# Windowed attention in the transformer layers: scores and value products moved to half-height row tiles of the PE array, with new K and V layouts and a new head order

A Trainium2 kernel in raw Bass, reviewed for correctness before it was run.

## The reference

~~~python
import numpy as np
import jax
import jax.numpy as jnp
def _softmax(x, axis=-1):
    return jax.nn.softmax(x, axis=axis)
def _gelu(x):
    return jax.nn.gelu(x, approximate=True)
def _silu(x):
    return jax.nn.silu(x)
def _sigmoid(x):
    return jax.nn.sigmoid(x)
def _layernorm(x, axis=-1, eps=1e-05):
    m = jnp.mean(x, axis=axis, keepdims=True)
    v = jnp.var(x, axis=axis, keepdims=True)
    return (x - m) / jnp.sqrt(v + eps)
def _scatter_add(tgt, idx, src, axis=0):
    return tgt.at[idx].add(src)
def _segment_sum(src, seg, n):
    return jax.ops.segment_sum(src, seg, n)
kernel_name = 'mk_sandwich_d1_jaxref_r8_123417'
def setup_inputs(seed: int=0):
    np.random.seed(seed)
    _w = jnp.asarray
    def _L0_attn_setup():
        import jax, jax.numpy as jnp
        import numpy as np
        EPS = 1e-08
        def rms_norm_multihead(x, weight):
            x32 = x.astype(jnp.float32)
            normed = x32 * jax.lax.rsqrt(jnp.mean(x32 * x32, axis=-1, keepdims=True) + EPS)
            return normed.astype(x.dtype) * weight
        key = jax.random.key(seed)
        k0, k1, k2 = jax.random.split(key, 3)
        B, L, D, H = (2, 128, 128, 16)
        d = D // H
        X = jax.random.normal(k0, (B, L, D), dtype=jnp.float32)
        Wq = jax.random.normal(k1, (D, D), dtype=jnp.float32) * 0.02
        Wv = jax.random.normal(k2, (D, D), dtype=jnp.float32) * 0.02
        q_norm_w = jnp.ones((H, d), dtype=jnp.float32)
        v_norm_w = jnp.ones((H, d), dtype=jnp.float32)
        return {'X': X, 'Wq': Wq, 'Wv': Wv, 'q_norm_w': q_norm_w, 'v_norm_w': v_norm_w}
    _L0_attn_in = _L0_attn_setup()
    def _L0_ffn_setup():
        import jax, jax.numpy as jnp
        import numpy as np
        DIM = 128
        DEPTH = 6
        HEADS = 16
        DIM_HEAD = 64
        WINDOW = 32
        INNER = HEADS * DIM_HEAD
        DIM_INNER = int(DIM * 4 * 2 / 3)
        QK_SCALE = 8.0
        def shift_tokens(t):
            a, s = jnp.split(t, 2, -1)
            s = jnp.pad(s, ((0, 0), (1, 0), (0, 0)))[:, :-1]
            return jnp.concatenate([a, s], -1)
        def l2norm(t):
            return t / jnp.maximum(jnp.linalg.norm(t, axis=-1, keepdims=True), 1e-12)
        def rotate_half(x):
            x1, x2 = jnp.split(x, 2, -1)
            return jnp.concatenate([-x2, x1], -1)
        def rotary_tables(n):
            half = jnp.arange(0, DIM_HEAD, 2, dtype=jnp.float32)
            inv_freq = 1.0 / 10000.0 ** (half / DIM_HEAD)
            t = jnp.arange(n, dtype=jnp.float32)
            freqs = t[:, None] * inv_freq[None, :]
            freqs = jnp.concatenate([freqs, freqs], -1)
            base_scale = (half + 0.4 * DIM_HEAD) / (1.4 * DIM_HEAD)
            power = (t - n // 2) / (WINDOW // 2)
            scale = base_scale[None, :] ** power[:, None]
            scale = jnp.concatenate([scale, scale], -1)
            return (freqs, scale)
        def local_attention(q, k, v):
            b, h, n, d = q.shape
            w = WINDOW
            nw = n // w
            bq = q.reshape(b, h, nw, w, d)
            bk = k.reshape(b, h, nw, w, d)
            bv = v.reshape(b, h, nw, w, d)
            def look(t):
                p = jnp.pad(t, ((0, 0), (0, 0), (1, 0), (0, 0), (0, 0)))
                return jnp.concatenate([p[:, :, :nw], p[:, :, 1:]], axis=3)
            bk2, bv2 = (look(bk), look(bv))
            seq = jnp.arange(n).reshape(nw, w)
            seq_p = jnp.pad(seq, ((1, 0), (0, 0)), constant_values=-1)
            jt = jnp.concatenate([seq_p[:nw], seq_p[1:]], axis=1)
            it = seq[:, :, None]
            jb = jt[:, None, :]
            mask = (it < jb) | (it > jb + w) | (jb == -1)
            sim = jnp.einsum('bhwie,bhwje->bhwij', bq, bk2) * QK_SCALE
            sim = jnp.where(mask, -jnp.finfo(sim.dtype).max, sim)
            attn = jax.nn.softmax(sim, -1)
            out = jnp.einsum('bhwij,bhwje->bhwie', attn, bv2)
            return out.reshape(b, h, n, d)
        def attn_layer(x, Wqkv, qs, ksc, Wo):
            b, n, _ = x.shape
            qkv = x @ Wqkv
            q, k, v = jnp.split(qkv, 3, -1)
            sh = lambda t: t.reshape(b, n, HEADS, DIM_HEAD).transpose(0, 2, 1, 3)
            q, k, v = (sh(q), sh(k), sh(v))
            q = l2norm(q) * qs
            k = l2norm(k) * ksc
            freqs, scale = rotary_tables(n)
            cos, sin = (jnp.cos(freqs), jnp.sin(freqs))
            q = q * cos * scale + rotate_half(q) * sin * scale
            inv = 1.0 / scale
            k = k * cos * inv + rotate_half(k) * sin * inv
            out = local_attention(q, k, v)
            out = out.transpose(0, 2, 1, 3).reshape(b, n, INNER)
            return out @ Wo
        def ffn_layer(x, g, bln, W1, b1, W2, b2):
            mu = x.mean(-1, keepdims=True)
            var = ((x - mu) ** 2).mean(-1, keepdims=True)
            xn = (x - mu) / jnp.sqrt(var + 1e-05) * g + bln
            hg = xn @ W1 + b1
            a, gate = jnp.split(hg, 2, -1)
            return a * jax.nn.gelu(gate, approximate=False) @ W2 + b2
        key = jax.random.key(seed)
        ks = jax.random.split(key, 8)
        B, N = (2, 256)
        init = lambda k, shape: jax.random.normal(k, shape, jnp.float32) * 0.02
        return {'x': jax.random.normal(ks[0], (B, N, DIM), jnp.float32), 'Wqkv': init(ks[1], (DEPTH, DIM, 3 * INNER)), 'q_scale': jnp.ones((DEPTH, DIM_HEAD), jnp.float32), 'k_scale': jnp.ones((DEPTH, DIM_HEAD), jnp.float32), 'Wo': init(ks[2], (DEPTH, INNER, DIM)), 'ln_g': jnp.ones((DEPTH, DIM), jnp.float32), 'ln_b': jnp.zeros((DEPTH, DIM), jnp.float32), 'W1': init(ks[3], (DEPTH, DIM, 2 * DIM_INNER)), 'b1': jnp.zeros((DEPTH, 2 * DIM_INNER), jnp.float32), 'W2': init(ks[4], (DEPTH, DIM_INNER, DIM)), 'b2': jnp.zeros((DEPTH, DIM), jnp.float32)}
    _L0_ffn_in = _L0_ffn_setup()
    _d = {'L0_attn_X': _L0_attn_in['X'], 'L0_attn_Wq': _L0_attn_in['Wq'], 'L0_attn_Wv': _L0_attn_in['Wv'], 'L0_attn_q_norm_w': _L0_attn_in['q_norm_w'], 'L0_attn_v_norm_w': _L0_attn_in['v_norm_w'], 'L0_ffn_Wqkv': _L0_ffn_in['Wqkv'], 'L0_ffn_q_scale': _L0_ffn_in['q_scale'], 'L0_ffn_k_scale': _L0_ffn_in['k_scale'], 'L0_ffn_Wo': _L0_ffn_in['Wo'], 'L0_ffn_ln_g': _L0_ffn_in['ln_g'], 'L0_ffn_ln_b': _L0_ffn_in['ln_b'], 'L0_ffn_W1': _L0_ffn_in['W1'], 'L0_ffn_b1': _L0_ffn_in['b1'], 'L0_ffn_W2': _L0_ffn_in['W2'], 'L0_ffn_b2': _L0_ffn_in['b2']}
    _x0 = _d['L0_attn_X']
    _d['L0_attn_X'] = jax.random.normal(jax.random.fold_in(jax.random.key(seed), 1), (2, 1024, 128), dtype=_x0.dtype)
    del _x0
    return _d
def reference(L0_attn_X, L0_attn_Wq, L0_attn_Wv, L0_attn_q_norm_w, L0_attn_v_norm_w, L0_ffn_Wqkv, L0_ffn_q_scale, L0_ffn_k_scale, L0_ffn_Wo, L0_ffn_ln_g, L0_ffn_ln_b, L0_ffn_W1, L0_ffn_b1, L0_ffn_W2, L0_ffn_b2):
    def _L0_attn_ref(X, Wq, Wv, q_norm_w, v_norm_w):
        import jax, jax.numpy as jnp
        import numpy as np
        EPS = 1e-08
        def rms_norm_multihead(x, weight):
            x32 = x.astype(jnp.float32)
            normed = x32 * jax.lax.rsqrt(jnp.mean(x32 * x32, axis=-1, keepdims=True) + EPS)
            return normed.astype(x.dtype) * weight
        B, L, D = X.shape
        H, d = q_norm_w.shape
        K = X.reshape(B, L, H, d)
        Q = rms_norm_multihead((X @ Wq.T).reshape(B, L, H, d), q_norm_w)
        V = rms_norm_multihead((X @ Wv.T).reshape(B, L, H, d), v_norm_w)
        W = jnp.cumsum(jnp.einsum('blhd,blhe->blhde', K, V), axis=1)
        out = jnp.einsum('blhd,blhde->blhe', Q, W).reshape(B, L, D)
        return out
    def _L0_ffn_ref(x, Wqkv, q_scale, k_scale, Wo, ln_g, ln_b, W1, b1, W2, b2):
        import jax, jax.numpy as jnp
        import numpy as np
        DIM = 128
        DEPTH = 6
        HEADS = 16
        DIM_HEAD = 64
        WINDOW = 32
        INNER = HEADS * DIM_HEAD
        DIM_INNER = int(DIM * 4 * 2 / 3)
        QK_SCALE = 8.0
        def shift_tokens(t):
            a, s = jnp.split(t, 2, -1)
            s = jnp.pad(s, ((0, 0), (1, 0), (0, 0)))[:, :-1]
            return jnp.concatenate([a, s], -1)
        def l2norm(t):
            return t / jnp.maximum(jnp.linalg.norm(t, axis=-1, keepdims=True), 1e-12)
        def rotate_half(x):
            x1, x2 = jnp.split(x, 2, -1)
            return jnp.concatenate([-x2, x1], -1)
        def rotary_tables(n):
            half = jnp.arange(0, DIM_HEAD, 2, dtype=jnp.float32)
            inv_freq = 1.0 / 10000.0 ** (half / DIM_HEAD)
            t = jnp.arange(n, dtype=jnp.float32)
            freqs = t[:, None] * inv_freq[None, :]
            freqs = jnp.concatenate([freqs, freqs], -1)
            base_scale = (half + 0.4 * DIM_HEAD) / (1.4 * DIM_HEAD)
            power = (t - n // 2) / (WINDOW // 2)
            scale = base_scale[None, :] ** power[:, None]
            scale = jnp.concatenate([scale, scale], -1)
            return (freqs, scale)
        def local_attention(q, k, v):
            b, h, n, d = q.shape
            w = WINDOW
            nw = n // w
            bq = q.reshape(b, h, nw, w, d)
            bk = k.reshape(b, h, nw, w, d)
            bv = v.reshape(b, h, nw, w, d)
            def look(t):
                p = jnp.pad(t, ((0, 0), (0, 0), (1, 0), (0, 0), (0, 0)))
                return jnp.concatenate([p[:, :, :nw], p[:, :, 1:]], axis=3)
            bk2, bv2 = (look(bk), look(bv))
            seq = jnp.arange(n).reshape(nw, w)
            seq_p = jnp.pad(seq, ((1, 0), (0, 0)), constant_values=-1)
            jt = jnp.concatenate([seq_p[:nw], seq_p[1:]], axis=1)
            it = seq[:, :, None]
            jb = jt[:, None, :]
            mask = (it < jb) | (it > jb + w) | (jb == -1)
            sim = jnp.einsum('bhwie,bhwje->bhwij', bq, bk2) * QK_SCALE
            sim = jnp.where(mask, -jnp.finfo(sim.dtype).max, sim)
            attn = jax.nn.softmax(sim, -1)
            out = jnp.einsum('bhwij,bhwje->bhwie', attn, bv2)
            return out.reshape(b, h, n, d)
        def attn_layer(x, Wqkv, qs, ksc, Wo):
            b, n, _ = x.shape
            qkv = x @ Wqkv
            q, k, v = jnp.split(qkv, 3, -1)
            sh = lambda t: t.reshape(b, n, HEADS, DIM_HEAD).transpose(0, 2, 1, 3)
            q, k, v = (sh(q), sh(k), sh(v))
            q = l2norm(q) * qs
            k = l2norm(k) * ksc
            freqs, scale = rotary_tables(n)
            cos, sin = (jnp.cos(freqs), jnp.sin(freqs))
            q = q * cos * scale + rotate_half(q) * sin * scale
            inv = 1.0 / scale
            k = k * cos * inv + rotate_half(k) * sin * inv
            out = local_attention(q, k, v)
            out = out.transpose(0, 2, 1, 3).reshape(b, n, INNER)
            return out @ Wo
        def ffn_layer(x, g, bln, W1, b1, W2, b2):
            mu = x.mean(-1, keepdims=True)
            var = ((x - mu) ** 2).mean(-1, keepdims=True)
            xn = (x - mu) / jnp.sqrt(var + 1e-05) * g + bln
            hg = xn @ W1 + b1
            a, gate = jnp.split(hg, 2, -1)
            return a * jax.nn.gelu(gate, approximate=False) @ W2 + b2
        for i in range(DEPTH):
            x = attn_layer(shift_tokens(x), Wqkv[i], q_scale[i], k_scale[i], Wo[i]) + x
            x = ffn_layer(shift_tokens(x), ln_g[i], ln_b[i], W1[i], b1[i], W2[i], b2[i]) + x
        return x
    x = L0_attn_X
    x = x + _layernorm(_L0_attn_ref(_layernorm(x, axis=-1), L0_attn_Wq, L0_attn_Wv, L0_attn_q_norm_w, L0_attn_v_norm_w), axis=-1)
    x = x + _layernorm(_L0_ffn_ref(_layernorm(x, axis=-1), L0_ffn_Wqkv, L0_ffn_q_scale, L0_ffn_k_scale, L0_ffn_Wo, L0_ffn_ln_g, L0_ffn_ln_b, L0_ffn_W1, L0_ffn_b1, L0_ffn_W2, L0_ffn_b2), axis=-1)
    return x
_drawn_inputs = setup_inputs
def setup_inputs(seed=0):
    import zlib
    import numpy as np
    out = dict(_drawn_inputs(seed))
    spreads = {'L0_attn_q_norm_w': (1.0, 0.2),
     'L0_attn_v_norm_w': (1.0, 0.2),
     'L0_ffn_q_scale': (1.0, 0.6),
     'L0_ffn_k_scale': (1.0, 0.6),
     'L0_ffn_ln_g': (1.0, 0.6),
     'L0_ffn_ln_b': (0.0, 0.8),
     'L0_ffn_b1': (0.0, 0.8),
     'L0_ffn_b2': (0.0, 0.346)}
    factors = {'L0_ffn_W1': 4.488, 'L0_ffn_W2': 4.424}
    for name, (base, spread) in spreads.items():
        noise = np.random.default_rng([zlib.crc32(name.encode()), seed]).standard_normal(out[name].shape)
        drawn = base * np.exp(spread * noise) if base else spread * noise
        out[name] = jnp.asarray(drawn.astype(out[name].dtype))
    for name, factor in factors.items():
        out[name] = (out[name] * factor).astype(out[name].dtype)
    return out
~~~

## The kernel before

This version passed the check below.

Parts that the change does not touch are left out, as marked.

~~~python
from contextlib import ExitStack
import concourse.bass as bass
from concourse import mybir
ALU = mybir.AluOpType
ACT = mybir.ActivationFunctionType
AX = mybir.AxisListType
F32 = mybir.dt.float32
I32 = mybir.dt.int32
P = 128
LAYERS = 6
BATCH, SEQ = 2, 1024
BPB = SEQ // P
NB = BATCH * BPB
PARTS = 4
PB = NB // PARTS
STEPS = LAYERS * NB
HEADS, DH = 16, 64
INNER = HEADS * DH
FT = INNER // P
WIN = 32
NW = P // WIN
FF = 341
FFT = [(0, 128), (128, 128), (256, FF - 256)]
LH, LD = 16, 8
LG = 4
LGH = LH // LG
SPREADS = 16 * 2 * (NW + 1)
MASKED = -4e37
SCORE_SCALE = 8.0
ROOTS = 2 * HEADS + 1
NEWTON = 3
ROOT_OPS = 3 + 3 * NEWTON
GUESS = float(0x5f3759df - 2 ** 22 - 2 ** 30)
# ... lines 34 to 38 left out
def build(nc, x_in, wqv_in, lin_w_in, wqkv_in, scales_in, wo_in, w1_in, b1_in, w2_in, cols_in,
          square_in, head_in, head_cols_in, window_in, rope_in, out):
    with ExitStack() as ctx:
        def sb(name, shape, stack=ctx):
            return stack.enter_context(nc.sbuf_tensor(name, shape, F32))
        def sem(name, stack=ctx):
            return stack.enter_context(nc.semaphore(name))
# ... lines 46 to 55 left out
class Weights:
    def __init__(self, nc, ctx, wqkv_in, scales_in, wo_in, w1_in, b1_in, w2_in, cols_in, window_in, rope_in):
        def sb(name, shape):
            return ctx.enter_context(nc.sbuf_tensor(name, shape, F32))
        def sem(name):
            return ctx.enter_context(nc.semaphore(name))
# ... lines 62 to 75 left out
    def load_tables(self, sp):
# ... lines 77 to 80 left out
        for t, (at, rows) in enumerate(FFT):
            sp.dma_start(self.b1[0:rows, t, :], self.b1_in[at:at + rows, :]).then_inc(self.tables_loaded, 16)
    def load_wqkv(self, sp, layer):
        sp.dma_start(self.wqkv[:, bass.ds(layer % 2, 1), :], self.wqkv_in[bass.ds(layer, 1), :, :]
# ... lines 85 to 95 left out
class Norm:
    def __init__(self, nc, ctx, tag, eps):
        self.eps = eps
        def sb(name, shape):
            return ctx.enter_context(nc.sbuf_tensor(f"{tag}_{name}", shape, F32))
        def sem(name):
            return ctx.enter_context(nc.semaphore(f"{tag}_{name}"))
# ... lines 103 to 106 left out
        self.inverted, self.done = sem("inverted"), sem("done")
    def vector(self, dve, k, src, dst, ready):
        def center(q):
            at, mean = PARTS * k + q + 1, self.mean[:, q * PB:(q + 1) * PB]
            ready(q)
            dve.tensor_reduce(mean, src(q), AX.X, ALU.add).then_inc(self.summed, 1)
            dve.wait_ge(self.summed, at)
            dve.tensor_scalar(mean, mean, 1.0 / P, None, ALU.mult).then_inc(self.meaned, 1)
            dve.wait_ge(self.meaned, at)
            dve.tensor_tensor(dst(q), src(q), bcast(mean, 2, P), ALU.subtract).then_inc(self.centered, 1)
        def sum_squares(q):
            dve.wait_ge(self.squared, PARTS * k + q + 1)
            dve.tensor_reduce(self.var[:, q * PB:(q + 1) * PB], self.sq[:, q * PB:(q + 1) * PB, :], AX.X, ALU.add)\
               .then_inc(self.varsum, 1)
        def scale(q):
            at, rstd = PARTS * k + q + 1, self.rstd[:, q * PB:(q + 1) * PB]
            dve.wait_ge(self.rooted, at)
            dve.reciprocal(rstd, self.std[:, q * PB:(q + 1) * PB]).then_inc(self.inverted, 1)
            dve.wait_ge(self.inverted, at)
            dve.tensor_tensor(dst(q), dst(q), bcast(rstd, 2, P), ALU.mult).then_inc(self.done, 1)
        for i in range(PARTS + 2):
            if i < PARTS:
# ... lines 129 to 131 left out
            if i >= 2:
                scale(i - 2)
    def scalar(self, act, k, dst, rooted=None):
        for i in range(PARTS + 1):
            if i < PARTS:
                act.wait_ge(self.centered, PARTS * k + i + 1)
                act.activation(self.sq[:, i * PB:(i + 1) * PB, :], dst(i), ACT.Square).then_inc(self.squared, 1)
            if i >= 1:
                part = slice((i - 1) * PB, i * PB)
# ... lines 141 to 145 left out
def linear_attention(nc, x_in, wqv_in, lin_w_in, square_in, head_in, head_cols_in, weights,
# ... lines 147 to 149 left out
    with ExitStack() as ctx:
        def sb(name, shape):
            return ctx.enter_context(nc.sbuf_tensor(name, shape, F32))
        def sem(name):
            return ctx.enter_context(nc.semaphore(name))
# ... lines 155 to 179 left out
        ps = ctx.enter_context(nc.psum_tensor("ps_lin", [P, 4096], F32))
# ... lines 181 to 199 left out
        block = ctx.enter_context(nc.Block())
        def part(tile):
            return lambda q: tile[:, q * PB:(q + 1) * PB, :]
        def bank(q):
# ... lines 204 to 237 left out
        def _(pe):
# ... lines 239 to 265 left out
            def score(n, u):
                pe.wait_ge(k_staged, n + 1)
                pe.wait_ge(heads_cut, n + 1)
                for g in range(LG):
# ... lines 270 to 272 left out
                    pe.matmul(psa[:, g * 512:(g + 1) * 512], k_feat[group, u, :], q_heads[group, u, :, :],
                              start=True, stop=True).then_inc(scored, 1)
            def turn_back(n):
                pe.wait_ge(oT_copied, n + 1)
# ... lines 277 to 312 left out
        def _(act):
            act.wait_ge(eps_set, 2)
            def stage_q(n, u):
                act.activation(q_feat[:, u, :], qT[:, bass.ds(n * P, P)], ACT.Copy).then_inc(q_staged, 1)
            def stage_k(n, u):
                act.activation(k_feat[:, u, :], xnT[:, bass.ds(n * P, P)], ACT.Copy).then_inc(k_staged, 1)
            def stage_v(n, u):
                act.activation(k_tok[:, u, :], xn[:, bass.ds(n, 1), :].rearrange("p a d -> p (a d)"), ACT.Copy)
                act.activation(v_tok[:, u, :], qv[:, bass.ds(n, 1), P:2 * P].rearrange("p a d -> p (a d)"),
                               ACT.Copy).then_inc(v_staged, 1)
            def copy_back(n):
                act.wait_ge(out_turned, n + 1)
                act.activation(o[:, bass.ds(n, 1), :].rearrange("p a d -> p (a d)"), ps_turn, ACT.Copy)\
                   .then_inc(out_copied, 1)
            def step(n, u):
# ... lines 328 to 334 left out
                act.wait_ge(out_done, n + 1)
                act.activation(oT[:, :], ps_out, ACT.Copy).then_inc(oT_copied, 1)
                if has_block(n + 2):
                    act.wait_ge(state_done, n + 1)
                    stage_v(n + 2, u)
            def copy_keys(q):
                act.wait_ge(keysT_done, q + 1)
                act.activation(xnT[:, bank(q)], psa[:, bank(q)], ACT.Copy).then_inc(keysT_copied, 1)
            norm.scalar(act, 0, part(xn), rooted=lambda q: copy_keys(q - 1) if q else None)
            copy_keys(PARTS - 1)
# ... lines 345 to 356 left out
            for q in range(PARTS):
                act.wait_ge(qsT_done, q + 1)
                act.activation(qT[:, bank(q)], psa[:, bank(q)], ACT.Copy).then_inc(qsT_copied, 1)
                if q == 0:
                    act.wait_ge(qsT_copied, 1)
# ... lines 362 to 377 left out
        def _(dve):
            norm.vector(dve, 0, part(x), part(xn), lambda q: dve.wait_ge(x_loaded[q], 16))
            for i in range(PARTS + 1):
                if i < PARTS:
                    dve.wait_ge(qv_squared, i + 1)
                    dve.tensor_reduce(qvss[:, i % 2, :], qvsq[:, i % 2, :, :].rearrange("p n (h d) -> p (n h) d", d=LD),
                                      AX.X, ALU.add).then_inc(qv_summed, 1)
                if i >= 1:
                    q, u = i - 1, (i - 1) % 2
# ... lines 387 to 406 left out
            for b in range(BATCH):
# ... lines 408 to 424 left out
                for n in range(base + BPB - 2, base + BPB):
                    step(n, n % 2)
            norm.vector(dve, 1, part(o), part(o), lambda q: dve.wait_ge(out_copied, PB * (q + 1)))
            norm.vector(dve, 2, part(x1), part(o), lambda q: dve.wait_ge(x1_summed, q + 1))
        @block.gpsimd
        def _(pool):
# ... lines 431 to 433 left out
            for q in range(PARTS):
                pool.wait_ge(qv_scaled, q + 1)
                pool.tensor_tensor(part(qv)(q), part(qv)(q), bcast(lin_w[:, :], 1, PB), ALU.mult)\
                    .then_inc(qv_weighted, 1)
            def cut_values(n, u):
# ... lines 439 to 455 left out
            for q in range(PARTS):
                pool.wait_ge(norm.done, PARTS + q + 1)
                pool.tensor_tensor(part(x1)(q), part(x)(q), part(o)(q), ALU.add).then_inc(x1_summed, 1)
def layers(nc, weights, xT, ident, mean_w, eps):
    with ExitStack() as ctx:
        def sb(name, shape):
            return ctx.enter_context(nc.sbuf_tensor(name, shape, F32))
        def sem(name):
            return ctx.enter_context(nc.semaphore(name))
        def psum(name):
            return ctx.enter_context(nc.psum_tensor(name, [P, 1024], F32))
        wqkv, wo, w1, w2, b1, cols = weights.wqkv, weights.wo, weights.w1, weights.w2, weights.b1, weights.cols
        window, rope, scales = weights.window, weights.rope, weights.scales
        table = sb("table", [P, 2, 4, DH])
        xs1 = sb("xs1", [P, 2, P + 1])
        carry1 = sb("carry1", [P, BPB + 1])
        squares = sb("squares", [P, 2, INNER])
        ss = sb("ss", [P, 2, HEADS])
        minus_half = sb("minus_half", [P, ROOTS])
        root_t = sb("root_t", [P, ROOTS])
        root = sb("root", [P, ROOTS])
        warm = sb("warm", [P, 1])
        warm_exp = sb("warm_exp", [P, 1])
        rot = sb("rot", [P, 2, 2, HEADS, 2, DH // 2])
        rot_sin = sb("rot_sin", [P, 2, HEADS, 2, DH // 2])
        qT = sb("qT", [P, FT, P])
        kT = sb("kT", [P, 2, FT, 2, WIN + P])
        vtok = sb("vtok", [P, 2, 2, FT, DH])
        vwin = sb("vwin", [P, NW, 2, FT, DH])
        sm = sb("sm", [P, HEADS, 2 * WIN])
        rowmax = sb("rowmax", [P, HEADS])
        probs = sb("probs", [P, HEADS, 2 * WIN])
        rowsum = sb("rowsum", [P, HEADS])
        rinv = sb("rinv", [P, HEADS])
        pT = sb("pT", [P, FT, P])
        attn = sb("attn", [P, HEADS, DH])
        attnT = sb("attnT", [P, FT, P])
        xs2 = sb("xs2", [P, P + 1])
        carry2 = sb("carry2", [P, BPB + 1])
        xc = sb("xc", [P, P])
        xcsq = sb("xcsq", [P, P])
        xhat = sb("xhat", [P, P])
        xn2 = sb("xn2", [P, P])
        gate = sb("gate", [P, 3, P])
        hid = sb("hid", [P, 3, P])
        r0, r1, r2, pm = psum("r0"), psum("r1"), psum("r2"), psum("pm")
        names = (
            "v_spread "
            "q_proj k_proj v_proj qT_done kT_done scores_done pT_done vwin_free attnT_done wo_done "
            "mean_done var_done rstd_spread up_done down_done "
            "staged1 carried1 qT_copied kT_copied k_carried q_squared k_squared v_copied exped pT_copied attnT_copied "
            "xc_squared gelued warmed warmed_exp "
            "cleared tabled q_turned k_turned q_summed k_summed refined "
            "masked maxed summed inverted normed residual1 shifted2 carried2 centered hatted "
            "xn2_ready gated x_ready "
            "cleared_pool max_taken q_folded k_folded q_added q_scaled k_added k_scaled"
        ).split()
        S = {name: sem(name) for name in names}
        S.update(tables_loaded=weights.tables_loaded, wqkv_loaded=weights.wqkv_loaded,
                 wo_loaded=weights.wo_loaded, w1_loaded=weights.w1_loaded, w2_loaded=weights.w2_loaded)
        block = ctx.enter_context(nc.Block())
        AHEAD, BEHIND = 2, 3
        def runs(n):
            return not isinstance(n, int) or 0 <= n < STEPS
        def slots(u):
            return (r0, r1, r2) if u == 0 else (r0, r2, r1)
        def run(eng, step):
            for n in range(-AHEAD, 4):
                step(n, n % 2)
            with eng.Fori(2, STEPS // 2 - 1) as j:
                step(2 * j, 0)
                step(2 * j + 1, 1)
            for n in range(STEPS - 2, STEPS + BEHIND):
                step(n, n % 2)
        def slot(n):
            return xT[:, bass.ds((n % NB) * P, P)]
        @block.sync
        def _(sp):
            def spread_v(n, u):
                turn = n + 1 if isinstance(n, int) else sp.snap(n + 1)
                sp.wait_ge(S["v_copied"], turn)
                sp.wait_ge(S["vwin_free"], turn)
                for s in range(2):
                    at = 2 * WIN * s
                    sp.dma_start(vwin[at:at + WIN, 0, s, :, :], vtok[P - WIN:P, 1 - u, s, :, :])\
                      .then_inc(S["v_spread"], 16)
                    sp.dma_start(vwin[at + WIN:at + 2 * WIN, 0, s, :, :], vtok[0:WIN, u, s, :, :])\
                      .then_inc(S["v_spread"], 16)
                    for w in range(1, NW):
                        sp.dma_start(vwin[at:at + 2 * WIN, w, s, :, :],
                                     vtok[WIN * (w - 1):WIN * (w + 1), u, s, :, :]).then_inc(S["v_spread"], 16)
            sp.wait_ge(S["cleared_pool"], 1)
            for n in range(4):
                spread_v(n, n % 2)
            with sp.Fori(0, LAYERS - 1) as layer:
                sp.wait_ge(S["v_proj"], 2 * NB * layer + 2)
                weights.load_wqkv(sp, layer + 1)
                with sp.Fori(2, NB // 2) as j:
                    spread_v(layer * NB + 2 * j, 0)
                    spread_v(layer * NB + 2 * j + 1, 1)
                used = sp.snap(NB * (layer + 1))
                spread_v(used, 0)
                sp.wait_ge(S["wo_done"], used)
# ... lines 559 to 570 left out
        def _(pe):
            def project(n, u, k, dst, done):
                pe.wait_ge(S["staged1"], n + 1)
                pe.wait_ge(S["wqkv_loaded"], 16 * (n // NB + 1))
                for c in range(2):
                    w = wqkv[:, bass.ds((n // NB) % 2, 1), k * INNER + c * 512:k * INNER + (c + 1) * 512]
                    pe.matmul(dst[:, c * 512:(c + 1) * 512], xs1[:, u, 0:P], w.rearrange("p a n -> p (a n)"),
                              start=True, stop=True).then_inc(S[done], 1)
            def transpose_all(dst, src, done):
                for f in range(FT):
                    last = pe.transpose(dst[:, f * P:(f + 1) * P], src[:, f * P:(f + 1) * P], ident)
                last.then_inc(S[done], 1)
            def score(n, u, dst):
                pe.wait_ge(S["qT_copied"], n + 1)
                pe.wait_ge(S["kT_copied"], n + 1)
                if not (isinstance(n, int) and n == 0):
                    pe.wait_ge(S["k_carried"], n)
                for f in range(FT):
                    for w in range(NW):
                        rows = slice(WIN * w, WIN * (w + 1))
                        last = pe.matmul(dst[rows, f * P:(f + 1) * P], qT[:, f, rows],
                                         kT[:, u, f, :, WIN * w:WIN * (w + 2)], start=True, stop=True)
                last.then_inc(S["scores_done"], 1)
            def attend(n, dst):
                pe.wait_ge(S["pT_copied"], n + 1)
                pe.wait_ge(S["v_spread"], SPREADS * (n + 1))
                for f in range(FT):
                    for w in range(NW):
                        rows = slice(WIN * w, WIN * (w + 1))
                        last = pe.matmul(dst[rows, f * P:(f + 1) * P], pT[:, f, rows], vwin[:, w, :, f, :],
                                         start=True, stop=True)
                last.then_inc(S["vwin_free"], 1)
            def out_project(n):
                pe.wait_ge(S["attnT_copied"], n + 1)
                pe.wait_ge(S["wo_loaded"], 16 * (n // NB + 1))
                for f in range(FT):
                    last = pe.matmul(pm[:, 512:512 + P], wo[:, f, :], attnT[:, f, :], start=(f == 0),
                                     stop=(f == FT - 1))
                last.then_inc(S["wo_done"], 1)
            def ff_mean(n):
                pe.wait_ge(S["residual1"], n + 1)
                pe.matmul(pm[:, 512:512 + P], mean_w, xs2[:, 0:P], start=True, stop=True).then_inc(S["mean_done"], 1)
            def ff_var(n):
                pe.wait_ge(S["xc_squared"], n + 1)
                if runs(n - 1):
                    pe.wait_ge(S["hatted"], n)
                pe.matmul(pm[:, 0:P], xcsq[:, :], mean_w, start=True, stop=True)\
                  .then_inc(S["var_done"], 1)
            def spread_rstd(n):
                pe.wait_ge(S["refined"], ROOT_OPS * (n + 4))
                if runs(n - 1):
                    pe.wait_ge(S["x_ready"], NB + n)
                pe.matmul(pm[:, 0:P], root[:, 2 * HEADS:ROOTS].broadcast_to([P, P]), ident,
                          start=True, stop=True).then_inc(S["rstd_spread"], 1)
            def ff_up(n, dst):
                pe.wait_ge(S["xn2_ready"], n + 1)
                pe.wait_ge(S["w1_loaded"], 16 * (n // NB + 1))
                for half in range(2):
                    for t, (at, rows) in enumerate(FFT):
                        last = pe.matmul(dst[0:rows, 512 * half + t * P:512 * half + (t + 1) * P],
                                         w1[:, half * FF + at:half * FF + at + rows], xn2[:, :],
                                         start=True, stop=True)
                last.then_inc(S["up_done"], 1)
            def ff_down(n):
# ... lines 635 to 637 left out
                pe.wait_ge(S["w2_loaded"], 48 * (n // NB + 1))
                for t, (at, rows) in enumerate(FFT):
                    last = pe.matmul(pm[:, 0:P], w2[0:rows, t, :], hid[0:rows, t, :], start=(t == 0),
                                     stop=(t == 2))
                last.then_inc(S["down_done"], 1)
            def step(n, u):
# ... lines 644 to 668 left out
                if runs(n):
                    pe.wait_ge(S["exped"], n + 1)
                    if runs(n + 2):
                        pe.wait_ge(S["k_turned"], 3 * (n + 3))
                    transpose_all(b, probs[:, :, :].rearrange("p h k -> p (h k)"), "pT_done")
                if runs(n + 1):
                    pe.wait_ge(S["q_scaled"], n + 2)
# ... lines 676 to 688 left out
                if runs(n - 2):
                    if runs(n + 1):
                        pe.wait_ge(S["kT_copied"], n + 2)
                    elif runs(n - 3):
                        pe.wait_ge(S["gated"], 3 * (n - 2))
# ... lines 694 to 703 left out
        def _(act):
            def stage(n, u):
                act.wait_ge(S["x_ready"], n + 1)
                if not (isinstance(n, int) and n == 0):
                    act.wait_ge(S["carried1"], n)
                x = slot(n)
                act.activation(xs1[0:64, u, 0:P], x[0:64, :], ACT.Copy)
                act.activation(xs1[64:P, u, 1:P + 1], x[64:P, :], ACT.Copy)
                act.activation(xs1[64:P, u, 0:1], carry1[64:P, bass.ds(n % BPB, 1)], ACT.Copy)\
                   .then_inc(S["staged1"], 1)
                act.activation(carry1[64:P, bass.ds(n % BPB + 1, 1)],
                               xT[64:P, bass.ds((n % NB) * P + P - 1, 1)], ACT.Copy).then_inc(S["carried1"], 1)
            def copy_k(n, u, src):
                if isinstance(n, int) and n == 0:
                    act.wait_ge(S["cleared_pool"], 2)
                act.wait_ge(S["kT_done"], n + 1)
                src = src[:, :].rearrange("p (f t) -> p f t", f=FT)
                for s in range(2):
                    rows = slice(64 * s, 64 * s + 64)
                    last = act.activation(kT[rows, u, :, s, WIN:WIN + P], src[rows, :, :], ACT.Copy)
                last.then_inc(S["kT_copied"], 1)
            def carry_k(n, u):
                act.wait_ge(S["kT_copied"], n + 1)
                for s in range(2):
                    rows = slice(64 * s, 64 * s + 64)
                    last = act.activation(kT[rows, 1 - u, :, s, 0:WIN], kT[rows, u, :, s, P:P + WIN], ACT.Copy)
                last.then_inc(S["k_carried"], 1)
            def square(n, k, src, proj, summed, done):
                if not (isinstance(n, int) and n == 0):
                    act.wait_ge(S[summed], n)
                for c in range(2):
                    act.wait_ge(S[proj], 2 * n + c + 1)
                    last = act.activation(squares[:, k, c * 512:(c + 1) * 512], src[:, c * 512:(c + 1) * 512],
                                          ACT.Square)
                last.then_inc(S[done], 1)
            def copy_v(n, u, src):
                if isinstance(n, int) and n == 0:
                    act.wait_ge(S["cleared_pool"], 1)
                else:
                    act.wait_ge(S["v_spread"], SPREADS * n)
                for c in range(2):
                    act.wait_ge(S["v_proj"], 2 * n + c + 1)
                    last = act.activation(vtok[:, u, :, 4 * c:4 * c + 4, :].rearrange("p s f d -> p f s d"),
                                          src[:, c * 512:(c + 1) * 512]
                                          .rearrange("p (f s d) -> p f s d", f=FT // 2, s=2), ACT.Copy)
                last.then_inc(S["v_copied"], 1)
            def exp(n):
                act.wait_ge(S["max_taken"], n + 1)
                act.activation(probs[:, :, :], sm[:, :, :], ACT.Exp, scale=SCORE_SCALE)\
                   .then_inc(S["exped"], 1)
            def copy_out(src, dst, waits, done, n):
                act.wait_ge(S[waits], n + 1)
                act.activation(dst[:, :, :].rearrange("p f t -> p (f t)"), src[:, :], ACT.Copy)\
                   .then_inc(S[done], 1)
            def ff_square(n):
                act.wait_ge(S["centered"], n + 1)
                act.activation(xcsq[:, :], xc[:, :], ACT.Square).then_inc(S["xc_squared"], 1)
            def ff_gelu(n, src):
                act.wait_ge(S["up_done"], n + 1)
                for t, (at, rows) in enumerate(FFT):
                    last = act.activation(gate[0:rows, t, :], src[0:rows, 512 + t * P:512 + (t + 1) * P],
                                          ACT.Gelu, bias=b1[0:rows, t, bass.ds(2 * (n // NB) + 1, 1)])
                last.then_inc(S["gelued"], 1)
            def step(n, u):
# ... lines 768 to 780 left out
                if runs(n):
                    copy_out(b, pT, "pT_done", "pT_copied", n)
                if runs(n + 1):
                    copy_out(c, qT, "qT_done", "qT_copied", n + 1)
                if runs(n + 1):
                    copy_k(n + 1, 1 - u, a)
# ... lines 787 to 795 left out
                if runs(n):
                    copy_out(c, attnT, "attnT_done", "attnT_copied", n)
            act.wait_ge(S["tables_loaded"], 7 * 16)
            act.wait_ge(S["cleared"], 1)
# ... lines 800 to 802 left out
        def _(dve):
            def tables(n, u):
                dve.tensor_tensor(table[:, u, :, :].rearrange("p k d -> p (k d)"),
                                  rope[:, bass.ds(n % BPB, 1), :, :].rearrange("p a k d -> p (a k d)"),
                                  scales[:, bass.ds(n // NB, 1), :, :].rearrange("p a k d -> p (a k d)"),
                                  ALU.mult).then_inc(S["tabled"], 1)
            def turn(n, u, k, src, squared, turned, added):
                dve.wait_ge(S[squared], n + 1)
                if not (isinstance(n, int) and n == 0):
# ... lines 812 to 817 left out
                for a in range(2):
                    sin = table[:, u, 2 * k + 1, 32 * a:32 * a + 32]
                    dve.tensor_tensor(rot_sin[:, k, :, a, :], v[:, :, 1 - a, :], bcast(sin, 1, HEADS),
                                      ALU.mult).then_inc(S[turned], 1)
            def norm_square(n, k, folded, summed):
                dve.wait_ge(S[folded], n + 1)
                dve.tensor_reduce(ss[:, k, :], squares[:, k, :].rearrange("p (h a d) -> p h a d", h=HEADS, a=2)
                                  [:, :, 0, :], AX.X, ALU.add).then_inc(S[summed], 1)
            def find_roots(n):
                before = ROOT_OPS * (n + 1)
# ... lines 828 to 833 left out
                if runs(n - 2):
                    dve.wait_ge(S["var_done"], n - 1)
                    dve.tensor_scalar(minus_half[:, 2 * HEADS:ROOTS], pm[:, 0:1], 1e-5, -0.5, ALU.add, ALU.mult)\
                       .then_inc(S["refined"], 1 if runs(n + 1) else 2)
                dve.wait_ge(S["refined"], before + 2)
# ... lines 839 to 842 left out
                dve.tensor_scalar(root[:, :].bitcast(I32), minus_half[:, :].bitcast(I32), -0.5, GUESS,
                                  ALU.mult, ALU.add).then_inc(S["refined"], 1)
                for i in range(NEWTON):
                    dve.wait_ge(S["refined"], before + 3 + 3 * i)
# ... lines 847 to 852 left out
                    dve.scalar_tensor_tensor(out=root[:, :], in0=root_t[:, :], scalar=1.5, in1=root[:, :],
                                             op0=ALU.add, op1=ALU.mult).then_inc(S["refined"], 1)
            def mask(n, u, src):
                dve.wait_ge(S["scores_done"], n + 1)
                m = window[:, bass.ds((n // 2) % 4, 1), :].rearrange("p a k -> p (a k)") if u == 0 \
                    else window[:, 1, :]
                dve.tensor_tensor(sm[:, :, :], src[:, :].rearrange("p (h k) -> p h k", h=HEADS),
                                  bcast(m, 1, HEADS), ALU.add).then_inc(S["masked"], 1)
                dve.wait_ge(S["masked"], n + 1)
                dve.tensor_reduce(rowmax[:, :], sm[:, :, :], AX.X, ALU.max).then_inc(S["maxed"], 1)
            def sums(n):
                dve.wait_ge(S["exped"], n + 1)
                dve.tensor_reduce(rowsum[:, :], probs[:, :, :], AX.X, ALU.add).then_inc(S["summed"], 1)
                dve.wait_ge(S["summed"], n + 1)
                dve.reciprocal(rinv[:, :], rowsum[:, :]).then_inc(S["inverted"], 1)
            def normalise(n, src):
                dve.wait_ge(S["vwin_free"], n + 2)
                dve.wait_ge(S["inverted"], n + 1)
                dve.tensor_tensor(attn[:, :, :], src[:, :].rearrange("p (h d) -> p h d", h=HEADS),
                                  bcast(rinv[:, :], 2, DH), ALU.mult).then_inc(S["normed"], 1)
            def residual1(n):
                dve.wait_ge(S["wo_done"], n + 1)
                y, x = pm[:, 512:512 + P], slot(n)
                dve.tensor_tensor(xs2[0:64, 0:P], y[0:64, :], x[0:64, :], ALU.add)
                dve.tensor_tensor(xs2[64:P, 1:P + 1], y[64:P, :], x[64:P, :], ALU.add).then_inc(S["shifted2"], 1)
                if not (isinstance(n, int) and n == 0):
                    dve.wait_ge(S["carried2"], n)
                dve.tensor_copy(xs2[64:P, 0:1], carry2[64:P, bass.ds(n % BPB, 1)])
                dve.wait_ge(S["shifted2"], n + 1)
                dve.tensor_tensor(x, y, x, ALU.add).then_inc(S["residual1"], 1)
                dve.tensor_copy(carry2[64:P, bass.ds(n % BPB + 1, 1)], xs2[64:P, P:P + 1])\
                   .then_inc(S["carried2"], 1)
            def center(n):
                dve.wait_ge(S["mean_done"], n + 1)
                dve.tensor_tensor(xc[:, :], xs2[:, 0:P], pm[:, 512:512 + P], ALU.subtract)\
                   .then_inc(S["centered"], 1)
            def ff_norm(n):
                dve.wait_ge(S["rstd_spread"], n + 1)
                dve.tensor_tensor(xhat[:, :], xc[:, :], pm[:, 0:P], ALU.mult).then_inc(S["hatted"], 1)
                dve.wait_ge(S["hatted"], n + 1)
                layer = n // NB
                dve.tensor_scalar(xn2[:, :], xhat[:, :], cols[:, 0, bass.ds(layer, 1)],
                                  cols[:, 1, bass.ds(layer, 1)], ALU.mult, ALU.add)\
                   .then_inc(S["xn2_ready"], 1)
            def ff_gate(n, src):
                dve.wait_ge(S["gelued"], n + 1)
                for t, (at, rows) in enumerate(FFT):
                    dve.scalar_tensor_tensor(out=hid[0:rows, t, :], in0=src[0:rows, t * P:(t + 1) * P],
                                             scalar=b1[0:rows, t, bass.ds(2 * (n // NB), 1)],
                                             in1=gate[0:rows, t, :], op0=ALU.add, op1=ALU.mult)\
                       .then_inc(S["gated"], 1)
            def residual2(n):
                dve.wait_ge(S["down_done"], n + 1)
                dve.wait_ge(S["residual1"], n + 1)
                dve.scalar_tensor_tensor(out=slot(n), in0=pm[:, 0:P], scalar=cols[:, 2, bass.ds(n // NB, 1)],
                                         in1=slot(n), op0=ALU.add, op1=ALU.add).then_inc(S["x_ready"], 1)
            def step(n, u):
                a, b, c = slots(u)
# ... lines 911 to 935 left out
                    normalise(n, b)
                if runs(n + 2):
                    norm_square(n + 2, 0, "q_folded", "q_summed")
            dve.memset(xs1[:, :, :], 0.0)
            dve.memset(minus_half[:, :], -0.5)
            dve.memset(carry1[:, :], 0.0).then_inc(S["cleared"], 1)
            dve.memset(carry2[:, :], 0.0).then_inc(S["x_ready"], NB)
            dve.wait_ge(S["tables_loaded"], 7 * 16)
            run(dve, step)
        @block.gpsimd
        def _(pool):
            pool.memset(vtok[:, :, :, :, :], 0.0).then_inc(S["cleared_pool"], 1)
            pool.memset(kT[:, :, :, :, :], 0.0).then_inc(S["cleared_pool"], 1)
            pool.memset(vwin[:, :, :, :, :], 0.0).then_inc(S["vwin_free"], 1)
            def add(n, u, k, turned, added):
                pool.wait_ge(S[turned], 3 * (n + 1))
                r = rot[:, u, k, :, :, :].rearrange("p h a d -> p h (a d)")
                pool.tensor_tensor(r, r, rot_sin[:, k, :, :, :].rearrange("p h a d -> p h (a d)"), ALU.add)\
                    .then_inc(S[added], 1)
            def fold(n, k, squared, folded):
                pool.wait_ge(S[squared], n + 1)
                halves = squares[:, k, :].rearrange("p (h a d) -> p h a d", h=HEADS, a=2)
                pool.tensor_tensor(halves[:, :, 0, :], halves[:, :, 0, :], halves[:, :, 1, :], ALU.add)\
                    .then_inc(S[folded], 1)
            def scale(n, u, k, added, scaled):
                pool.wait_ge(S[added], n + 1)
                pool.wait_ge(S["refined"], ROOT_OPS * (n + 1))
                r = rot[:, u, k, :, :, :].rearrange("p h a d -> p h (a d)")
                pool.tensor_tensor(r, r, bcast(root[:, k * HEADS:(k + 1) * HEADS], 2, DH), ALU.mult)\
                    .then_inc(S[scaled], 1)
            def take_max(n):
                pool.wait_ge(S["maxed"], n + 1)
                pool.tensor_tensor(sm[:, :, :], sm[:, :, :], bcast(rowmax[:, :], 2, 2 * WIN), ALU.subtract)\
                    .then_inc(S["max_taken"], 1)
            def step(n, u):
# ... lines 971 to 976 left out
                if runs(n + 2):
                    fold(n + 2, 1, "k_squared", "k_folded")
                    fold(n + 2, 0, "q_squared", "q_folded")
                    add(n + 2, u, 1, "k_turned", "k_added")
                    add(n + 2, u, 0, "q_turned", "q_added")
            run(pool, step)
def last_norm(nc, x1, xT, ident, eps, out):
    with ExitStack() as ctx:
        y = ctx.enter_context(nc.sbuf_tensor("y", [P, NB, P], F32))
        ps = ctx.enter_context(nc.psum_tensor("ps_last", [P, NB * P], F32))
        turned = ctx.enter_context(nc.semaphore("turned"))
        added = ctx.enter_context(nc.semaphore("added"))
        stored = ctx.enter_context(nc.semaphore("stored"))
        norm = Norm(nc, ctx, "ln_last", eps[:, 0:1])
        block = ctx.enter_context(nc.Block())
        def part(tile):
            return lambda q: tile[:, q * PB:(q + 1) * PB, :]
        @block.tensor
        def _(pe):
# ... lines 996 to 1003 left out
        def _(dve):
            norm.vector(dve, 0, lambda q: ps[:, q * PB * P:(q + 1) * PB * P].rearrange("p (n d) -> p n d", n=PB),
                        part(y), lambda q: dve.wait_ge(turned, q + 1))
        @block.gpsimd
        def _(pool):
            for q in range(PARTS):
                pool.wait_ge(norm.done, q + 1)
                pool.tensor_tensor(part(y)(q), part(y)(q), part(x1)(q), ALU.add).then_inc(added, 1)
        @block.sync
        def _(sp):
# ... lines 1014 to 1044 left out
def kernel(L0_attn_X, L0_attn_Wq, L0_attn_Wv, L0_attn_q_norm_w, L0_attn_v_norm_w, L0_ffn_Wqkv,
# ... lines 1046 to 1068 left out
    args = [nc.dram_tensor(name, v.shape, mybir.dt.from_np(v.dtype), kind="ExternalInput").ap()
            for name, v in laid.items()]
    out = nc.dram_tensor("out_x", (BATCH * SEQ, P), F32, kind="ExternalOutput").ap()
# ... lines 1072 to 1075 left out
~~~

## The change

The earlier version packed two heads into one 128-row contraction by keeping zero-padded copies of K and V, so half of every score and value product was multiplication by zero. This version drops the padding. Each head contracts over its own 64 partitions, and the two row halves of the array write to two different PSUM banks so that they can run side by side. Heads therefore pass through score, softmax, transpose and value product in a permuted order; the row sums and the output projection index that order, and K copies and carries become single instructions.

~~~diff
--- before.py
+++ after.py
@@ -478,11 +478,11 @@
         warm_exp = sb("warm_exp", [P, 1])
         rot = sb("rot", [P, 2, 2, HEADS, 2, DH // 2])
         rot_sin = sb("rot_sin", [P, 2, HEADS, 2, DH // 2])
         qT = sb("qT", [P, FT, P])
-        kT = sb("kT", [P, 2, FT, 2, WIN + P])
-        vtok = sb("vtok", [P, 2, 2, FT, DH])
-        vwin = sb("vwin", [P, NW, 2, FT, DH])
+        kT = sb("kT", [P, 2, FT, WIN + P])
+        vtok = sb("vtok", [P, 2, 2, FT // 2, 2 * DH])
+        vwin = sb("vwin", [P, NW, FT, DH])
         sm = sb("sm", [P, HEADS, 2 * WIN])
         rowmax = sb("rowmax", [P, HEADS])
         probs = sb("probs", [P, HEADS, 2 * WIN])
         rowsum = sb("rowsum", [P, HEADS])
@@ -501,8 +501,9 @@
         r0, r1, r2, pm = psum("r0"), psum("r1"), psum("r2"), psum("pm")
         names = (
             "v_spread "
             "q_proj k_proj v_proj qT_done kT_done scores_done pT_done vwin_free attnT_done wo_done "
+            "score_begun attend_begun "
             "mean_done var_done rstd_spread up_done down_done "
             "staged1 carried1 qT_copied kT_copied k_carried q_squared k_squared v_copied exped pT_copied attnT_copied "
             "xc_squared gelued warmed warmed_exp "
             "cleared tabled q_turned k_turned q_summed k_summed refined "
@@ -530,21 +531,24 @@
         def slot(n):
             return xT[:, bass.ds((n % NB) * P, P)]
         @block.sync
         def _(sp):
+            def heads_of(part):
+                return part.rearrange("p i (s d) -> p (i s) d", s=2)
             def spread_v(n, u):
                 turn = n + 1 if isinstance(n, int) else sp.snap(n + 1)
                 sp.wait_ge(S["v_copied"], turn)
                 sp.wait_ge(S["vwin_free"], turn)
-                for s in range(2):
-                    at = 2 * WIN * s
-                    sp.dma_start(vwin[at:at + WIN, 0, s, :, :], vtok[P - WIN:P, 1 - u, s, :, :])\
+                for e in range(2):
+                    at = 2 * WIN * e
+                    sp.dma_start(vwin[at:at + WIN, 0, :, :], heads_of(vtok[P - WIN:P, 1 - u, e, :, :]))\
                       .then_inc(S["v_spread"], 16)
-                    sp.dma_start(vwin[at + WIN:at + 2 * WIN, 0, s, :, :], vtok[0:WIN, u, s, :, :])\
+                    sp.dma_start(vwin[at + WIN:at + 2 * WIN, 0, :, :], heads_of(vtok[0:WIN, u, e, :, :]))\
                       .then_inc(S["v_spread"], 16)
                     for w in range(1, NW):
-                        sp.dma_start(vwin[at:at + 2 * WIN, w, s, :, :],
-                                     vtok[WIN * (w - 1):WIN * (w + 1), u, s, :, :]).then_inc(S["v_spread"], 16)
+                        sp.dma_start(vwin[at:at + 2 * WIN, w, :, :],
+                                     heads_of(vtok[WIN * (w - 1):WIN * (w + 1), u, e, :, :]))\
+                          .then_inc(S["v_spread"], 16)
             sp.wait_ge(S["cleared_pool"], 1)
             for n in range(4):
                 spread_v(n, n % 2)
             with sp.Fori(0, LAYERS - 1) as layer:
@@ -584,28 +588,38 @@
                 pe.wait_ge(S["qT_copied"], n + 1)
                 pe.wait_ge(S["kT_copied"], n + 1)
                 if not (isinstance(n, int) and n == 0):
                     pe.wait_ge(S["k_carried"], n)
+                pe.sem_inc(S["score_begun"], 1)
                 for f in range(FT):
-                    for w in range(NW):
-                        rows = slice(WIN * w, WIN * (w + 1))
-                        last = pe.matmul(dst[rows, f * P:(f + 1) * P], qT[:, f, rows],
-                                         kT[:, u, f, :, WIN * w:WIN * (w + 2)], start=True, stop=True)
+                    for s in range(2):
+                        half = slice(DH * s, DH * (s + 1))
+                        at = 512 * s + 2 * WIN * f
+                        for w in range(NW):
+                            rows = slice(WIN * w, WIN * (w + 1))
+                            last = pe.matmul(dst[rows, at:at + 2 * WIN], qT[half, f, rows],
+                                             kT[half, u, f, WIN * w:WIN * (w + 2)], start=True, stop=True)
                 last.then_inc(S["scores_done"], 1)
             def attend(n, dst):
                 pe.wait_ge(S["pT_copied"], n + 1)
                 pe.wait_ge(S["v_spread"], SPREADS * (n + 1))
-                for f in range(FT):
-                    for w in range(NW):
-                        rows = slice(WIN * w, WIN * (w + 1))
-                        last = pe.matmul(dst[rows, f * P:(f + 1) * P], pT[:, f, rows], vwin[:, w, :, f, :],
-                                         start=True, stop=True)
+                pe.sem_inc(S["attend_begun"], 1)
+                for i in range(FT // 2):
+                    for s in range(2):
+                        for e in range(2):
+                            half = slice(2 * WIN * e, 2 * WIN * (e + 1))
+                            at = 512 * e + DH * (2 * i + s)
+                            for w in range(NW):
+                                rows = slice(WIN * w, WIN * (w + 1))
+                                last = pe.matmul(dst[rows, at:at + DH], pT[half, (FT // 2) * s + i, rows],
+                                                 vwin[half, w, 2 * i + s, :], start=True, stop=True)
                 last.then_inc(S["vwin_free"], 1)
             def out_project(n):
                 pe.wait_ge(S["attnT_copied"], n + 1)
                 pe.wait_ge(S["wo_loaded"], 16 * (n // NB + 1))
                 for f in range(FT):
-                    last = pe.matmul(pm[:, 512:512 + P], wo[:, f, :], attnT[:, f, :], start=(f == 0),
+                    last = pe.matmul(pm[:, 512:512 + P], wo[:, f, :], attnT[:, (f % 2) * (FT // 2) + f // 2, :],
+                                     start=(f == 0),
                                      stop=(f == FT - 1))
                 last.then_inc(S["wo_done"], 1)
             def ff_mean(n):
                 pe.wait_ge(S["residual1"], n + 1)
@@ -716,19 +730,13 @@
             def copy_k(n, u, src):
                 if isinstance(n, int) and n == 0:
                     act.wait_ge(S["cleared_pool"], 2)
                 act.wait_ge(S["kT_done"], n + 1)
-                src = src[:, :].rearrange("p (f t) -> p f t", f=FT)
-                for s in range(2):
-                    rows = slice(64 * s, 64 * s + 64)
-                    last = act.activation(kT[rows, u, :, s, WIN:WIN + P], src[rows, :, :], ACT.Copy)
-                last.then_inc(S["kT_copied"], 1)
+                act.activation(kT[:, u, :, WIN:WIN + P], src[:, :].rearrange("p (f t) -> p f t", f=FT), ACT.Copy)\
+                   .then_inc(S["kT_copied"], 1)
             def carry_k(n, u):
                 act.wait_ge(S["kT_copied"], n + 1)
-                for s in range(2):
-                    rows = slice(64 * s, 64 * s + 64)
-                    last = act.activation(kT[rows, 1 - u, :, s, 0:WIN], kT[rows, u, :, s, P:P + WIN], ACT.Copy)
-                last.then_inc(S["k_carried"], 1)
+                act.activation(kT[:, 1 - u, :, 0:WIN], kT[:, u, :, P:P + WIN], ACT.Copy).then_inc(S["k_carried"], 1)
             def square(n, k, src, proj, summed, done):
                 if not (isinstance(n, int) and n == 0):
                     act.wait_ge(S[summed], n)
                 for c in range(2):
@@ -742,11 +750,11 @@
                 else:
                     act.wait_ge(S["v_spread"], SPREADS * n)
                 for c in range(2):
                     act.wait_ge(S["v_proj"], 2 * n + c + 1)
-                    last = act.activation(vtok[:, u, :, 4 * c:4 * c + 4, :].rearrange("p s f d -> p f s d"),
+                    last = act.activation(vtok[:, u, :, 2 * c:2 * c + 2, :].rearrange("p e i x -> p i e x"),
                                           src[:, c * 512:(c + 1) * 512]
-                                          .rearrange("p (f s d) -> p f s d", f=FT // 2, s=2), ACT.Copy)
+                                          .rearrange("p (i e x) -> p i e x", i=2, e=2), ACT.Copy)
                 last.then_inc(S["v_copied"], 1)
             def exp(n):
                 act.wait_ge(S["max_taken"], n + 1)
                 act.activation(probs[:, :, :], sm[:, :, :], ACT.Exp, scale=SCORE_SCALE)\
@@ -861,9 +869,11 @@
                 dve.wait_ge(S["masked"], n + 1)
                 dve.tensor_reduce(rowmax[:, :], sm[:, :, :], AX.X, ALU.max).then_inc(S["maxed"], 1)
             def sums(n):
                 dve.wait_ge(S["exped"], n + 1)
-                dve.tensor_reduce(rowsum[:, :], probs[:, :, :], AX.X, ALU.add).then_inc(S["summed"], 1)
+                dve.tensor_reduce(rowsum[:, :].rearrange("p (e i s) -> p s i e", e=2, i=FT // 2),
+                                  probs[:, :, :].rearrange("p (s i e) k -> p s i e k", s=2, i=FT // 2),
+                                  AX.X, ALU.add).then_inc(S["summed"], 1)
                 dve.wait_ge(S["summed"], n + 1)
                 dve.reciprocal(rinv[:, :], rowsum[:, :]).then_inc(S["inverted"], 1)
             def normalise(n, src):
                 dve.wait_ge(S["vwin_free"], n + 2)
@@ -944,10 +954,10 @@
             run(dve, step)
         @block.gpsimd
         def _(pool):
             pool.memset(vtok[:, :, :, :, :], 0.0).then_inc(S["cleared_pool"], 1)
-            pool.memset(kT[:, :, :, :, :], 0.0).then_inc(S["cleared_pool"], 1)
-            pool.memset(vwin[:, :, :, :, :], 0.0).then_inc(S["vwin_free"], 1)
+            pool.memset(kT[:, :, :, :], 0.0).then_inc(S["cleared_pool"], 1)
+            pool.memset(vwin[:, :, :, :], 0.0).then_inc(S["vwin_free"], 1)
             def add(n, u, k, turned, added):
                 pool.wait_ge(S[turned], 3 * (n + 1))
                 r = rot[:, u, k, :, :, :].rearrange("p h a d -> p h (a d)")
                 pool.tensor_tensor(r, r, rot_sin[:, k, :, :, :].rearrange("p h a d -> p h (a d)"), ALU.add)\
~~~

## The check

The check is the build for the chip, then a run in the instruction-level simulator with its race detector on. The run must end, and the outputs must be finite and agree with the reference within bounds. The ways it can end:

A. it passes
B. a data race: two accesses to the same memory (SBUF, PSUM or DRAM) that nothing orders, a PSUM bank conflict among them
C. a semaphore race: a wait that different increments can meet, or an increment or clear that is not ordered with a wait and can change what the wait sees
D. deadlock or hang: instructions wait on each other for ever, whether the build finds the cycle, the simulator stops, or the run times out
E. NaN or inf turns up in an output or on the way
F. wrong values: finite, but they differ from the reference by more than the check allows
G. a read of memory that was never written or still holds another tile's data, or an access out of bounds
H. the build refuses the kernel: no space, an operand or instruction that the hardware rules do not allow, or a check of the builder such as low-precision accumulation
I. the chip stops the program with an error

## The review, before the run

**Head order, the largest risk.** Write f = 2i+e and head = 2f+s = 4i+2e+s.
- `score` writes at `512 * s + 2 * WIN * f`, so `sm` and `probs` hold slot 8s+f.
- The mask and row maximum treat all slots alike.
- `transpose_all` takes slots in pairs, so block 4s+i has e in its partition half. `attend` reads `pT[half, (FT // 2) * s + i, rows]`, which matches.
- `copy_v` splits columns as (i e x) with x = (s d), and `heads_of` yields index 2i+s. `vwin[half, w, 2 * i + s, :]` is therefore head 4i+2e+s.
- `attend` writes slot 8e+2i+s. `sums` writes `rowsum` as (e i s) from `probs` as (s i e), so `rinv` has the same order as `attn`.
- The transpose of `attn` gives block 4e+i with partition 64s+d. `out_project` reads block `(f % 2) * (FT // 2) + f // 2`, which is 4e+i, against `wo[:, f, :]`.

The chain closes.

**PSUM coverage and banks.** Both loops write 16 disjoint 64-column pieces and cover all 1024 columns on all four quadrants. In `score`, row half s always goes to bank s of the slot; in `attend`, row half e goes to bank e. Two row tiles therefore never share a bank within a call. This is what the Trainium skill's PSUM page requires of different row tiles. Different w write different quadrants. Every matmul has `start=True, stop=True`, so clearing written-bits loses no partial sum.

**Bank reuse against ACT and DVE.** The write order now alternates banks instead of finishing bank 0 first. All waits still precede the first matmul (`qT_copied`, `kT_copied` and `k_carried`, or `pT_copied` and `v_spread`). No ordering relied on bank 1 being written late. The readers wait for `scores_done` or `vwin_free` from the last matmul. The Trainium skill's TensorE page says matmuls complete in program order even across tiles, so one increment is enough.

**New semaphores.** `score_begun` and `attend_begun` rise once per step, 96 at most, and nothing waits on them. They cannot block anything or satisfy a wait wrongly. They also place an instruction between the waits and the first row-tiled matmul, so a weight load for the other row group sits behind the waits.

**DMA counts.** `spread_v` issues 2 × (2 + 3) = 10 DMAs of 16, which is 160 and equals `SPREADS`. `attend` waits for 160(n+1), and the next spread waits for `vwin_free`, so no two steps' transfers overlap. `copy_v` still waits for all earlier spreads before it overwrites `vtok`. Source and destination shapes agree: [32, 8, 64] or [64, 8, 64].

**K buffers.** The copy fills `WIN:WIN + P`, and the carry moves 128:160 into 0:32 of the other parity. `score` reads 32w to 32w+64, at most 160. Waits and increments are one each, as before. The initial carry is zeroed by `pool.memset(kT[:, :, :, :], 0.0)` and reached through `cleared_pool` and `kT_copied`. Zeros in `vtok` cover the first look-back.

**Operand rules.** Each matmul has K = 64 from partition 0 or 64 on both operands, M = 32 at output partition 32w, and N = 64. Linear attention already uses row slices, and the old code used 32-column output tiles. The combined 64 by 32 tile is new but legal by start partition. The reduce in `sums` has four free input dimensions and three output dimensions, within the four-dimension operand layout. It writes 16 distinct elements.

**Space and numerics.** `kT` and `vwin` both halve in size. The dropped terms were exact zeros in fp32.

**Least trust.** The row-tiled loops in `score` and `attend` deserve it. They depend on the race detector accepting one completion increment across two row groups, and on the builder inferring the mixed tile size.

Chances: A 0.74, B 0.09, C 0.03, D 0.02, E 0.01, F 0.03, G 0.01, H 0.06, I 0.01.
Forecast: A.

## The result

The version passed the check. It also gave the right result on a Trainium2 chip.

## Which parts matter

Each of these was run through the same check:

- the change without its part at lines 538 to 592 (from `for s in range(2):`) of the kernel before: was refused by the build ("IndexError: too many indices for AP: access pattern is 4-dimensional, but 5 were indexed /   line 54, in build: layers(nc, weights, xT, ident, mean_w, eps) /   line 533, in layers: @block.sync")
- the change without its part at lines 597 to 607 (from `for f in range(FT):`) of the kernel before: was refused by the build ("IndexError: too many indices for AP: access pattern is 4-dimensional, but 5 were indexed /   line 710, in _: run(pe, step) /   line 525, in run: step(n, n % 2)")
- the change without its part at lines 865 to 949 (from `dve.tensor_reduce(rowsum[:, :], probs[:, :, :], AX.X, ALU.add).then_in`) of the kernel before: was refused by the build ("IndexError: too many indices for AP: access pattern is 4-dimensional, but 5 were indexed /   line 1080, in kernel: build(nc, *args, out) /   line 54, in build: layers(nc, weights, xT, ident, mean_w, eps)")

## Why

The change holds because every consumer reads each head where its producer put it, and because the two row halves of the array never write the same bank in one call.

**Head order.** Write head = 4i+2e+s.
- `score` puts it in slot 8s+2i+e through `at = 512 * s + 2 * WIN * f`, with f = 2i+e. The transpose of `probs` then gives block 4s+i with e as the partition half, which `pT[half, (FT // 2) * s + i, rows]` reads.
- V reaches the same place. `copy_v` splits by `(i e x)`, and `heads_of` makes the index 2i+s, read as `vwin[half, w, 2 * i + s, :]`.
- `attend` writes slot 8e+2i+s, and `sums` stores `rowsum` as `(e i s)`, so `rinv` matches `attn`.
- `out_project` reads block 4e+i as `(f % 2) * (FT // 2) + f // 2`.

A small slip here would give finite wrong values. With the old reduce in `sums`, `rowsum` slot 1 would hold the sum for head 2 (s=0, i=0, e=1), while `attn` slot 1 is head 1 (e=0, i=0, s=1). That slip is not run on its own.

**Banks.** A bank holds 512 fp32 values. Row half s writes at `512 * s`, and in `attend` row half e writes at `512 * e`, so each half keeps its own bank of the slot. Keeping the natural order, head 2f+s at `f * P + 64 * s`, would have put both row tiles into one bank and quadrant. The review's cited rule forbids that when they run together. The permutation avoids this; whether another loop order could have kept the natural order is not shown, and the natural order is not run.

**Order against readers.** In each loop the waits come before the first matmul and one increment follows the last: `last.then_inc(S["scores_done"], 1)` and `last.then_inc(S["vwin_free"], 1)`. The readers wait on these in `mask` and `normalise`. An increment on an earlier matmul could have released a reader while columns were still being written (not run).

**V and K buffers.** `spread_v` issues 2 × (2 + 3) = 10 DMAs of 16, or 160, equal to `SPREADS = 16 * 2 * (NW + 1)`. `attend` waits for `SPREADS * (n + 1)`, and the next spread waits for `vwin_free`. A `vwin` window w holds tokens 32(w−1) to 32(w+1). `kT[half, u, f, WIN * w:WIN * (w + 2)]` covers the same tokens, because 32 carried columns stand in front.

**What the partial runs decide.** All three were refused with "too many indices for AP: access pattern is 4-dimensional, but 5 were indexed". The old `spread_v` and `attend` index `vwin` five deep, and the old memsets index `kT` and `vwin` five deep. These runs show that the old indices in `spread_v`, in `attend` and in the memsets do not build with the new rank. None of them reached simulation, so they say nothing about head order, banks or semaphores. The third part contains both `sums` and the memsets, so its refusal does not test the reduce.

**What stays open.** Nothing waits on `score_begun` or `attend_begun`, and removing only those increments is not run, so their need is unknown. The reuse of `r0`, `r1` and `r2` between steps rests partly on waits in left-out lines, which the change does not touch. The pass of the race detector supports them.

## On a chip

A simulator pass alone may leave open whether row tiles that overlap in time disturb each other in PSUM: the Trainium skill's PSUM page records that two row tiles writing one bank and quadrant raise an error or give silently wrong sums. Here the code keeps them in separate banks within each call, and the version gave the right result on a Trainium2 chip. Whether it became faster is shown by nothing above.

## The review in hindsight

The review was right. The deciding step was to follow one head, 4i+2e+s, through `score`, the first transpose, `attend`, `sums`, the second transpose and `out_project`, and to find the same index at each hand-over. The bank check, one row half per bank within a call, answered the other main suspicion.

One claim went beyond its support: "so a weight load for the other row group sits behind the waits". No printed line shows how the waits attach to instructions or what `pe.sem_inc` does to weight loads, and no run removes those increments alone. It should have been given as a guess. The finding that the two semaphores cannot block anything did not depend on it, because nothing waits on them.

"Linear attention already uses row slices" also leans on `group`, whose definition is left out above. The legality of the new tiles rested better on their start partitions, 0 or 64 for the operands and 32w for the output.

## What to carry to other kernels

When a change splits the contraction into row tiles, check first that row tiles which may run together do not write one PSUM bank and quadrant, then follow the resulting head order through every later reader. Side arrays such as row sums, and the block pairing of the next matmul, must follow the order of the array they are combined with; here that order differs between the scores and the value products. When a buffer loses a dimension, find every index into it, memsets and DMAs included: in the three runs above, each part left in its old form was refused at the build.
